# A change to a kernel

A Trainium2 kernel in raw Bass. Each change is traced through the code before it is run; then its result is given, and at the end why.

## The inputs

From the reference program:

~~~python
kernel_name = 'mk_cond_resid_d4_seqx_r4_4c448d'
~~~

The reference program's inputs, by name, type and shape:

~~~text
x: float32 [4, 512, 256]
itok_B_0_8: int32 [4]
itok_B_0_7: int32 [4]
itok_B_0_2: int32 [4]
L0_cond_W1: float32 [10, 256, 64]
L0_cond_b1: float32 [10, 64]
L0_cond_W2: float32 [10, 64, 256]
L0_cond_b2: float32 [10, 256]
L0_cond_gamma: float32 [10, 256]
L0_cond_beta: float32 [10, 256]
L1_cond_weight: float32 [8, 256, 256]
L1_cond_bias: float32 [8, 256]
L2_cond_expert_wi: float32 [4, 256, 1024]
L2_cond_expert_wo: float32 [4, 1024, 256]
L2_cond_share_wi: float32 [3, 256, 1024]
L2_cond_share_wo: float32 [3, 1024, 256]
L2_cond_gate_vecs: float32 [3, 4]
L2_cond_gate_w1: float32 [1024, 256]
L2_cond_gate_w2: float32 [256, 4]
L3_cond_W1: float32 [256, 64]
L3_cond_b1: float32 [64]
L3_cond_v: float32 [64]
~~~

## The kernel

This version passes the check below. Parts that the changes do not touch are left out, as marked.

~~~python
from contextlib import ExitStack
import concourse.bass as bass
from concourse import mybir
ALU = mybir.AluOpType
ACT = mybir.ActivationFunctionType
AX = mybir.AxisListType
F32 = mybir.dt.float32
F32R = mybir.dt.float32r
BF16 = mybir.dt.bfloat16
I32 = mybir.dt.int32
P = 128
NEG = -1e30
LN_EPS = 1e-5
GATE_TEMP = 0.1
class Steps:
    def __init__(self, sem, names, first=0):
        self.sem, self.names, self.first = sem, names.split(), first
    def at(self, i, name):
        return i * len(self.names) + (self.names.index(name) + 1 - self.first * len(self.names))
# ... lines 20 to 25 left out
):
    B, S, D = x.shape
    KD = D // P
    R = S // P
    A = L0_W1.shape[2]
# ... lines 31 to 40 left out
    NT = L2_gate_vecs.shape[0]
    NE = L2_gate_vecs.shape[1]
    assert PAIRS % RING == 0 and HALVES % 2 == 0 and HP == 2
    A_SLOT = dict(xT=22, hid=24, subj_w=25, adapt=26, stats=27, xb=28, norm=28, normT=30, x1_hi=31, x1_lo=33, y=34, base=37)
    GATE_PART = 38
    C_SLOT = dict(gate=1, logits=2, gates=3, comb=3, x3_split=5, rows=6, val=8, att=8, scores=10, prefix=11, suffix=12,
                  max=13, arg=14, exp=14, prob_hi=15, prob_lo=15, out=20)
# ... lines 48 to 54 stand in the diff
        def psum(name, shape):
            return ctx.enter_context(nc.psum_tensor(name, shape, F32))
        def sem(name):
            return ctx.enter_context(nc.semaphore(name))
        ident = sb("ident", [P, P])
        ones = sb("ones", [P, P])
        rel_sign = sb("rel_sign", [P, R, S], BF16)
        jcol_i = sb("jcol_i", [P, R], I32)
        jcol = sb("jcol", [P, 2, R])
        zeros = sb("zeros", [P, S], BF16)
        half_pow = sb("half_pow", [P, R])
        type_bc_i = sb("type_bc_i", [P, B], I32)
# ... lines 67 to 87 left out
        w1_hi = sb("w1_hi", [P, KD, A], F32R)
        w1_lo = sb("w1_lo", [P, KD, A], F32R)
        w2 = sb("w2", [A + 1, D])
        w2_hi = sb("w2_hi", [A + 1, D], F32R)
        w2_lo = sb("w2_lo", [A + 1, D], F32R)
        b1 = sb("b1", [A, 1])
        gamma = sb("gamma", [P, KD])
        beta = sb("beta", [P, KD])
        subj_w = sb("subj_w", [P, KD, D])
        subj_wT_hi = sb("subj_wT_hi", [P, KD, D], F32R)
        subj_wT_lo = sb("subj_wT_lo", [P, KD, D], F32R)
        subj_b = sb("subj_b", [P, KD])
        xbT = sb("xbT", [P, KD, S])
# ... lines 101 to 111 left out
        opT_hi = sb("opT_hi", [P, KD, S], F32R)
        opT_lo = sb("opT_lo", [P, KD, S], F32R)
# ... lines 114 to 143 left out
        prob = sb("prob", [P, R, S])
# ... lines 145 to 152 left out
        ps_net = psum("ps_net", [P, 2, KD, S])
        ps_side = psum("ps_side", [P, 2, S])
        types_in, small_in, gate_in = sem("types_in"), sem("small_in"), sem("gate_in")
        x0_in = [sem("x0_in0"), sem("x0_in1")]
        x_in, w1_in, a_in, subj_in, out_stored = sem("x_in"), sem("w1_in"), sem("a_in"), sem("subj_in"), sem("out_stored")
        raw_in = [sem("raw_in0"), sem("raw_in1")]
        zeros_ready, const_ready, const_step, rel_ready, att_w_ready = (
            sem("zeros_ready"), sem("const_ready"), sem("const_step"), sem("rel_ready"), sem("att_w_ready"))
        par_step, par_exp_done, par_l2_ready = sem("par_step"), sem("par_exp_done"), sem("par_l2_ready")
        x2_hi_ready, x2_lo_ready = sem("x2_hi_ready"), sem("x2_lo_ready")
        w_hi_ready, w_lo_ready = sem("w_hi_ready"), sem("w_lo_ready")
        hid_done, hid_hi_ready, hid_lo_ready = sem("hid_done"), sem("hid_hi_ready"), sem("hid_lo_ready")
        net_chunk_done = sem("net_chunk_done")
        evac_act, evac_dve, base_ready = sem("evac_act"), sem("evac_dve"), sem("base_ready")
        a_pe = Steps(sem("a_pe"), "xT0 xT1 hid subj_wT adapt0 adapt1 normT0 normT1 y0 y1", 1)
        a_act = Steps(sem("a_act"), "xhi0 xhi1 hid subj_w_hi x1hi0 x1hi1", 1)
# ... lines 169 to 179 stand in the diff
                                    "val_hi val_lo prefix suffix max1 max2 max3 "
                                    "arg0 arg1 arg2 phi0 plo0 phi1 phi2 plo2 phi3 plo3 "
                                    "den0 rden0 out0 out1 den1 rden1 out2 out3")
        c_pool = Steps(sem("c_pool"), "arg3 plo1")
        e_pe = Steps(sem("e_pe"), "gate_h logits rows0 att0 rows1 att1 score_row score_col out0 out1 out2 out3")
        e_act = Steps(sem("e_act"), "last0 gate_exp gated0 gated1 gated2 x3hi0 x3hi1 att0 rows0 att1 rows1 val_hi score_col max0 exp0 exp1 exp2 exp3 late0 late1 late2 late3")
        e_dve = Steps(sem("e_dve"), "par mask gate_h gate_max gate_rec gates comb0 comb1 comb2 comb3 last1 ones x3lo0 x3lo1 "
# ... lines 187 to 189 left out
        e_pool = Steps(sem("e_pool"), "comb0 comb1 comb2 val_lo arg3 plo1 late0 late1 late2 late3")
        block = ctx.enter_context(nc.Block())
        def f32(ap):
            return ap.bitcast(F32)
        def c_steps(i, final):
            return (e_pe, e_act, e_dve, e_pool, 0) if final else (c_pe, c_act, c_dve, c_pool, i)
        def score_banks(final):
            return (ps_net[:, 1, 0], ps_net[:, 1, 1]) if final else (ps_side[:, 1], ps_side[:, 0])
# ... lines 198 to 201 left out
        def rows_half(h):
            return slice(h * HS, (h + 1) * HS)
# ... lines 204 to 220 left out
        def _(sp):
# ... lines 222 to 224 left out
            def load_params(i):
# ... lines 226 to 228 left out
                with nc.allow_non_contiguous_dma(reason="a few vectors, one element to a partition"):
                    sp.dma_start(w1[:], L0_W1[la].rearrange("o (k p) a -> p (o k) a", p=P)).then_inc(w1_in, 16)
                    sp.dma_start(b1[:], L0_b1[la].rearrange("o a -> a o")).then_inc(w1_in, 16)
                    sp.dma_start(w2[0:A], L0_W2[la].rearrange("o a d -> (o a) d")).then_inc(a_in, 16)
                    sp.dma_start(w2[A:A + 1], L0_b2[la]).then_inc(a_in, 16)
                    sp.dma_start(gamma[:], L0_gamma[la].rearrange("o (k p) -> p (o k)", p=P)).then_inc(a_in, 16)
                    sp.dma_start(beta[:], L0_beta[la].rearrange("o (k p) -> p (o k)", p=P)).then_inc(a_in, 16)
                    sp.dma_start(subj_w[:], L1_weight[su].rearrange("o (k p) d -> p (o k) d", p=P)).then_inc(subj_in, 16)
                    sp.dma_start(subj_b[:], L1_bias[su].rearrange("o (k p) -> p (o k)", p=P)).then_inc(subj_in, 16)
# ... lines 238 to 257 left out
            def batch(b, first, last):
                kind = sp.value_load(type_row[0:1, bass.ds(b, 1)], min_val=0, max_val=NT - 1)
                for h in range(HALVES):
                    if not (first and h == 0):
                        load_half(b, h, kind)
                    if h == 4 and not last:
                        if first:
                            sp.wait_ge(p_dve.sem, p_dve.at(0, "x2T1"))
                        else:
                            sp.wait_ge(a_dve.sem, a_dve.at(b, "x2T1"))
# ... lines 268 to 272 left out
            for h in range(2):
                rows = slice(h * R // 2, (h + 1) * R // 2)
                sp.dma_start(x_rows[:, rows], x[0:1, rows_half(h)].rearrange("o (r p) d -> p (o r) d", p=P)).then_inc(x0_in[h], 16)
# ... lines 276 to 287 left out
        def _(pe):
# ... lines 289 to 306 left out
            def transpose_subj(bank):
                for k in range(KD):
                    for o in range(KD):
                        c = k * D + o * P
                        last = nc.tensor.transpose(bank[:, c:c + P], subj_w[:, o, k * P:(k + 1) * P], ident[:])
                return last
# ... lines 313 to 318 left out
            def stage_a(slot, i, after_c):
# ... lines 320 to 328 left out
                if slot == A_SLOT["subj_w"]:
                    pe.wait_ge(subj_in, 32 * (i + 1))
                    pe.wait_ge(a_dve.sem, a_dve.at(i, "xlo1"))
                    transpose_subj(ps_side[:, 1]).then_inc(a_pe.sem, 1)
                if slot == A_SLOT["hid"]:
                    pe.wait_ge(a_act.sem, a_act.at(i, "xhi1"))
                    pe.wait_ge(a_dve.sem, a_dve.at(i, "xlo0"))
                    pe.wait_ge(a_pool.sem, a_pool.at(i, "w1_lo"))
                    product(ps_side[0:A, 0], [(w1_hi[:, k], w1_lo[:, k], opT_hi[:, k], opT_lo[:, k]) for k in range(KD)],
                            (a_dve.sem, a_dve.at(i, "xlo1"))).then_inc(a_pe.sem, 1)
                if slot == A_SLOT["adapt"]:
                    for t in range(2):
                        if t == 0:
                            pe.wait_ge(a_pool.sem, a_pool.at(i, "w2_lo"))
                            pe.wait_ge(a_dve.sem, a_dve.at(i, "hid_lo"))
                        else:
                            pe.wait_ge(a_dve.sem, a_dve.at(i, "subj_w_lo"))
                        adapt_half(ps_side[:, t], t).then_inc(a_pe.sem, 1)
                if 0 <= slot - A_SLOT["normT"] < KD:
                    k = slot - A_SLOT["normT"]
                    pe.wait_ge(a_dve.sem, a_dve.at(i, "norm"))
                    for r in range(R):
                        last = nc.tensor.transpose(ps_side[:, k, r * P:(r + 1) * P], norm[:, r, k * P:(k + 1) * P], ident[:])
                    last.then_inc(a_pe.sem, 1)
                if 0 <= slot - A_SLOT["y"] < KD:
                    o = slot - A_SLOT["y"]
                    pe.wait_ge(a_act.sem, a_act.at(i, "x1hi0"))
                    product(ps_side[:, o], [(subj_wT_hi[:, k, o * P:(o + 1) * P], subj_wT_lo[:, k, o * P:(o + 1) * P],
                                             opT_hi[:, k], opT_lo[:, k]) for k in range(KD)],
                            (a_dve.sem, a_dve.at(i, "x1lo1")), (a_act.sem, a_act.at(i, "x1hi1"))).then_inc(a_pe.sem, 1)
            def prologue():
                warm = ps_net[:, 1, 1]
                pe.wait_ge(zeros_ready, 1)
                keep_warm(WARM_XT, warm)
                pe.wait_ge(const_ready, 2)
                for h in range(2):
                    pe.wait_ge(x0_in[h], 16)
                    transpose_half(ps_side[:, h], x_rows, h).then_inc(p_pe.sem, 1)
                keep_warm(WARM_HID, warm)
                for h in range(2):
                    rows = rows_half(h)
                    pe.wait_ge(p_act.sem, p_act.at(0, f"xhi{h}"))
# ... lines 371 to 392 stand in the diff
                                       [(subj_wT_hi[:, k, cols], subj_wT_lo[:, k, cols], opT_hi[:, k, rows], opT_lo[:, k, rows]) for k in range(KD)],
                                       (p_dve.sem, p_dve.at(0, f"x1lo{h}")))
                    last.then_inc(p_pe.sem, 1)
            def keep_warm(n, bank):
                for _ in range(n):
                    mm(bank, zeros[:, 0:P], zeros[:], start=True, stop=True)
            def nets_in_sbuf(i, nets):
                pe.wait_ge(evac_act, NG * i + nets)
                pe.wait_ge(evac_dve, NG * i + nets)
            def gate_terms(first_net, end_net):
                if first_net == 0:
                    pe.wait_ge(gate_in, 32)
                for o in range(KD):
                    for c in range(first_net * KD, end_net * KD):
                        last = mm(ps_side[:, 0, o:o + 1], gate_w1[:, c, o * P:(o + 1) * P], netT[:, c // KD, c % KD, 0:1],
                                  start=(o == 0 and c == 0), stop=(c == NG * KD - 1), skip_group_check=True)
                return last
            def gate_logits():
                for o in range(KD):
                    last = mm(ps_side[:, 1, 0:NG], gate_h[:, o], gate_w2[:, o], start=(o == 0), stop=(o == KD - 1))
                return last
            def transpose_rows(t):
                for r in (2 * t, 2 * t + 1):
                    for k in range(KD):
                        c = (r % 2) * D + k * P
                        last = nc.tensor.transpose(ps_side[:, t, c:c + P], x3T[:, k, r * P:(r + 1) * P], ident[:])
# ... lines 419 to 561 left out
            def batch(b, first, last):
                for q in range(SLOTS):
# ... lines 564 to 568 left out
                    if q == (END_GATE_PART if last else GATE_PART):
                        if not last:
                            pe.wait_ge(a_dve.sem, a_dve.at(b + 1, "x2T0"))
# ... lines 572 to 592 left out
        def _(act):
            fn = nc.scalar.activation
            def stage_a(slot, i, after_c):
                if 0 <= slot - A_SLOT["xT"] < KD:
# ... lines 597 to 600 left out
                    fn(opT_hi[:, k], ps_side[:, k], ACT.Copy).then_inc(a_act.sem, 1)
                if slot == A_SLOT["hid"]:
                    act.wait_ge(a_pe.sem, a_pe.at(i, "hid"))
                    fn(hT[:], ps_side[0:A, 0], ACT.Relu, bias=b1[:]).then_inc(a_act.sem, 1)
                if slot == A_SLOT["subj_w"]:
                    act.wait_ge(a_pe.sem, a_pe.at(i, "subj_wT"))
                    fn(subj_wT_hi[:].rearrange("p k d -> p (k d)"), ps_side[:, 1], ACT.Copy).then_inc(a_act.sem, 1)
                if 0 <= slot - A_SLOT["x1_hi"] < KD:
                    k = slot - A_SLOT["x1_hi"]
                    act.wait_ge(a_dve.sem, a_dve.at(i, f"x1T{k}"))
                    fn(opT_hi[:, k], x1T[:, k], ACT.Copy).then_inc(a_act.sem, 1)
            def stage_c(slot, i):
                if slot == C_SLOT["logits"]:
                    act.wait_ge(c_dve.sem, c_dve.at(i, "gate_max"))
                    fn(gate_e[:], ps_side[:, 1, 0:NG], ACT.Exp, bias=neg_gmax[:], accum_out=gate_sum[:]).then_inc(c_act.sem, 1)
                if slot == C_SLOT["x3_split"]:
                    for k in range(KD):
                        act.wait_ge(c_dve.sem, c_dve.at(i, f"comb{k}3"))
                        fn(opT_hi[:, k], x3T[:, k], ACT.Copy).then_inc(c_act.sem, 1)
# ... lines 620 to 623 left out
                if slot == C_SLOT["att"]:
                    act.wait_ge(c_pe.sem, c_pe.at(i, "att"))
                    fn(attT[:], ps_side[0:A, 0], ACT.Tanh, bias=att_b[:]).then_inc(c_act.sem, 1)
                attention(slot, i, False)
            def attention(slot, i, final):
                pe_s, act_s, dve_s, pool_s, n = c_steps(i, final)
                if slot == C_SLOT["scores"]:
                    act.wait_ge(pe_s.sem, pe_s.at(n, "score_col"))
                    fn(score_col[:], score_banks(final)[1][:, 0:R], ACT.Copy).then_inc(act_s.sem, 1)
                if slot == C_SLOT["suffix"]:
                    act.wait_ge(dve_s.sem, dve_s.at(n, "prefix"))
                    fn(max_row[:], prefix_max[:, 1:S + 1], ACT.Identity, bias=c_buffers(final)[0][:, 3:4]).then_inc(act_s.sem, 1)
                if 0 <= slot - C_SLOT["exp"] < R:
# ... lines 637 to 640 left out
                    fn(prob[:, l], prob[:, l], ACT.Exp, bias=score_col[:, l:l + 1]).then_inc(act_s.sem, 1)
            def copy_rows(t, dst):
                return fn(dst[:, 2 * t:2 * t + 2].rearrange("p r d -> p (r d)"), ps_side[:, t], ACT.Copy)
            def last_gates(slot):
                if slot == END_GATE - 1:
                    act.wait_ge(net_chunk_done, (B - 1) * SLOTS + HALF0_END + 1)
                    fn(netT[:, NG - 1, :, 0:HS], ps_net[:, (NETS - 1) % 2, 0].rearrange("p (k s) -> p k s", k=KD), ACT.Copy).then_inc(e_act.sem, 1)
                if slot == END_GATE:
                    act.wait_ge(e_dve.sem, e_dve.at(0, "gate_max"))
                    fn(gate_e[:], ps_side[:, 1, 0:NG], ACT.Exp, bias=neg_gmax[:], accum_out=gate_sum[:]).then_inc(e_act.sem, 1)
                if slot == END_GATE + 1:
                    act.wait_ge(e_dve.sem, e_dve.at(0, "gates"))
                    for n in range(NG - 1):
                        half = netT[:, n, :, rows_half(1)]
                        fn(half, half, ACT.Copy, scale=gates[:, n:n + 1]).then_inc(e_act.sem, 1)
            def last_rows():
                _, x3_end, vh, _ = c_buffers(True)
                for h in range(2):
                    act.wait_ge(e_dve.sem, e_dve.at(0, "last1" if h else "comb3"))
                    fn(opT_hi[:, :, rows_half(h)], x3T[:, :, rows_half(h)], ACT.Copy).then_inc(e_act.sem, 1)
                for h in range(2):
                    act.wait_ge(e_pe.sem, e_pe.at(0, f"att{h}"))
                    fn(attT[:, rows_half(h)], ps_hid[0:A, h, 0:HS], ACT.Tanh, bias=att_b[:]).then_inc(e_act.sem, 1)
# ... lines 664 to 666 left out
                fn(vh[:, :, 0:D], x3_end[:], ACT.Copy).then_inc(e_act.sem, 1)
            def split_weights(b, p, free):
                w, half = p % RING, p // HP
                act.wait_ge(raw_in[half % 2], 32 * ((HALVES // 2) * b + half // 2 + 1))
                if free:
                    act.wait_ge(net_chunk_done, b * SLOTS + 2 * (p - RING) + 2)
                c = slice((p % HP) * 2 * P, (p % HP + 1) * 2 * P)
                fn(wi_hi[:, w], raw_wi[:, half % 2, :, c], ACT.Copy)
                fn(wo_hi[:, w], raw_wo[:, half % 2, 2 * (p % HP):2 * (p % HP) + 2], ACT.Copy).then_inc(w_hi_ready, 1)
            def split_x2(b):
                for k in range(KD):
                    act.wait_ge(a_dve.sem, a_dve.at(b, f"x2T{k}"))
                    fn(x2T_hi[:, k], next_x2T[:, k], ACT.Copy).then_inc(x2_hi_ready, 1)
            def evacuate(b, net):
# ... lines 681 to 688 left out
                if net >= 2:
                    fn(netT[:, net - 1, 0], ps_net[:, net % 2, 0], ACT.Copy).then_inc(evac_act, 1)
            def batch(b, first, last):
                for q in range(SLOTS):
# ... lines 693 to 695 left out
                    fn(hid_hi[:, q % 2], ps_hid[:, q % 2], ACT.Relu).then_inc(hid_hi_ready, 1)
                    if first and q == 0:
                        act.wait_ge(par_step, 2)
                        fn(gate_prob[:], gate_prob[:], ACT.Exp, scale=1.0 / GATE_TEMP).then_inc(par_exp_done, 1)
                    p = pair_to_split(q, last)
                    if p is not None and p < PAIRS:
                        split_weights(b, p, not (first and p < RING))
                    elif p is not None:
                        split_weights(b + 1, p - PAIRS, True)
# ... lines 705 to 716 left out
            def halves(bank):
                return bank.rearrange("p (k s) -> p k s", k=KD)
            kind = act.value_load(type_id.rearrange("(o b) -> o b", o=1)[0:1, 0:1], min_val=0, max_val=NT - 1)
            for h in range(2):
                act.wait_ge(p_pe.sem, p_pe.at(0, f"xT{h}"))
                fn(opT_hi[:, :, rows_half(h)], halves(ps_side[:, h]), ACT.Copy).then_inc(p_act.sem, 1)
            e, cols = bass.ds(kind, 1), slice(0, F // 2)
            act.dma_start(raw_wi[:, 0], L2_expert_wi[e, :, cols].rearrange("o (k p) f -> p (o k) f", p=P)).then_inc(raw_in[0], 16)
            act.dma_start(raw_wo[:, 0], L2_expert_wo[e, cols].rearrange("o (c p) d -> p (o c) d", p=P)).then_inc(raw_in[0], 16)
# ... lines 726 to 733 stand in the diff
            with nc.allow_non_contiguous_dma(reason="two vectors, one element to a partition"):
                act.dma_start(att_b[:], L3_b1.rearrange("(a o) -> a o", o=1)).then_inc(small_in, 16)
                act.dma_start(att_v[:], L3_v.rearrange("(a o) -> a o", o=1)).then_inc(small_in, 16)
            act.dma_start(att_w[:], L3_W1.rearrange("(k p) a -> p k a", p=P)).then_inc(small_in, 16)
# ... lines 738 to 747 stand in the diff
            split_weights(0, 2, False)
            batch(0, True, False)
            with act.Fori(1, B - 1) as b:
                batch(b, False, False)
            batch(B - 1, False, True)
            last_rows()
            for q in range(SLOTS):
                attention(q, B - 1, True)
            for t in range(R):
                act.wait_ge(e_dve.sem, e_dve.at(0, "late_rden"))
                fn(norm[:, t], out_bank(t, "late")[:, 0:D], ACT.Copy, scale=rden_late[:, t:t + 1]).then_inc(e_act.sem, 1)
        @block.vector
        def _(dve):
            v = nc.vector
            def stage_a(slot, i):
                def here(name):
                    dve.wait_ge(a_dve.sem, a_dve.at(i, name))
                if slot == A_SLOT["xT"]:
                    dve.wait_ge(w1_in, 32 * (i + 1))
                    v.tensor_copy(w1_hi[:], w1[:]).then_inc(a_dve.sem, 1)
                if 0 <= slot - A_SLOT["xT"] < KD:
                    k = slot - A_SLOT["xT"]
                    dve.wait_ge(a_act.sem, a_act.at(i, f"xhi{k}"))
                    v.tensor_tensor(opT_lo[:, k], ps_side[:, k], f32(opT_hi[:, k]), ALU.subtract).then_inc(a_dve.sem, 1)
                if slot == A_SLOT["xT"] + 1:
                    dve.wait_ge(a_in, 64 * (i + 1))
                    v.tensor_copy(w2_hi[:], w2[:]).then_inc(a_dve.sem, 1)
                if slot == A_SLOT["hid"]:
# ... lines 776 to 778 left out
                    v.tensor_tensor(hT_lo[0:A], hT[:], f32(hT_hi[0:A]), ALU.subtract).then_inc(a_dve.sem, 1)
                if slot == A_SLOT["subj_w"]:
                    dve.wait_ge(a_act.sem, a_act.at(i, "subj_w_hi"))
                    v.tensor_tensor(subj_wT_lo[:].rearrange("p k d -> p (k d)"), ps_side[:, 1],
                                    f32(subj_wT_hi[:].rearrange("p k d -> p (k d)")), ALU.subtract).then_inc(a_dve.sem, 1)
                if slot == A_SLOT["adapt"]:
                    for t in range(2):
                        dve.wait_ge(a_pe.sem, a_pe.at(i, f"adapt{t}"))
                        rows = slice(2 * t, 2 * t + 2)
                        v.tensor_tensor(norm[:, rows].rearrange("p r d -> p (r d)"), ps_side[:, t],
                                        x_rows[:, rows].rearrange("p r d -> p (r d)"), ALU.add).then_inc(a_dve.sem, 1)
                if slot == A_SLOT["stats"]:
                    here("sum1")
                    norm_steps(slice(0, R), here, lambda ins: ins.then_inc(a_dve.sem, 1))
                if slot == A_SLOT["xb"]:
                    here("xlo1")
                    for k in range(KD):
                        v.scalar_tensor_tensor(out=xbT[:, k], in0=f32(opT_hi[:, k]), scalar=beta[:, k:k + 1], in1=f32(opT_lo[:, k]),
                                               op0=ALU.add, op1=ALU.add).then_inc(a_dve.sem, 1)
                if slot == A_SLOT["norm"]:
                    dve.wait_ge(a_pool.sem, a_pool.at(i, "rstd"))
                    for r in range(R):
                        last = v.tensor_scalar(norm[:, r], norm[:, r], mean[:, r:r + 1], rstd[:, r:r + 1], ALU.subtract, ALU.mult)
                    last.then_inc(a_dve.sem, 1)
                if 0 <= slot - A_SLOT["normT"] < KD:
                    k = slot - A_SLOT["normT"]
                    dve.wait_ge(a_pe.sem, a_pe.at(i, f"normT{k}"))
                    here(f"xb{k}")
                    v.scalar_tensor_tensor(out=x1T[:, k], in0=ps_side[:, k], scalar=gamma[:, k:k + 1], in1=xbT[:, k],
                                           op0=ALU.mult, op1=ALU.add).then_inc(a_dve.sem, 1)
                if slot == A_SLOT["x1_lo"]:
                    here("x1T1")
                    for k in range(KD):
                        dve.wait_ge(a_act.sem, a_act.at(i, f"x1hi{k}"))
                        v.tensor_tensor(opT_lo[:, k], x1T[:, k], f32(opT_hi[:, k]), ALU.subtract).then_inc(a_dve.sem, 1)
                if 0 <= slot - A_SLOT["y"] < KD:
                    k = slot - A_SLOT["y"]
                    dve.wait_ge(a_pe.sem, a_pe.at(i, f"y{k}"))
                    v.scalar_tensor_tensor(out=next_x2T[:, k], in0=ps_side[:, k], scalar=subj_b[:, k:k + 1], in1=x1T[:, k],
                                           op0=ALU.add, op1=ALU.add).then_inc(a_dve.sem, 1)
            def make_mask(i, final):
                _, _, dve_s, _, n = c_steps(i, final)
# ... lines 821 to 827 stand in the diff
                if part == 0:
                    dve.wait_ge(pe_s.sem, pe_s.at(n, "gate_h"))
                    for o in range(KD):
                        last = v.tensor_scalar(gate_h[:, o], ones[:], ps_side[:, 0, o:o + 1], 0.0, ALU.mult, ALU.max)
                    last.then_inc(dve_s.sem, 1)
                if part == 1:
                    dve.wait_ge(pe_s.sem, pe_s.at(n, "logits"))
                    v.tensor_reduce(neg_gmax[:], ps_side[:, 1, 0:NG], AX.X, ALU.max, negate=True).then_inc(dve_s.sem, 1)
                if part == 2:
# ... lines 837 to 839 left out
                    v.tensor_scalar(gates[:], gate_e[:], gate_rec[:, 0:1], None, ALU.mult).then_inc(dve_s.sem, 1)
                    dve.wait_ge(dve_s.sem, dve_s.at(n, "gates"))
                    dve.wait_ge(base_ready, i + 1)
            def last_gates(slot):
# ... lines 844 to 850 left out
                for n in {END_GATE: (0,), END_GATE + 1: (1, 2), END_GATE + 2: (3,)}.get(slot, ()):
# ... lines 852 to 854 left out
                    v.scalar_tensor_tensor(out=half, in0=netT[:, n, :, rows_half(0)], scalar=gates[:, n:n + 1], in1=half,
                                           op0=ALU.mult, op1=ALU.add).then_inc(e_dve.sem, 1)
            def last_rows():
# ... lines 858 to 860 left out
                v.scalar_tensor_tensor(out=half, in0=ps_net[:, (NETS - 1) % 2, 1].rearrange("p (k s) -> p k s", k=KD),
                                       scalar=gates[:, NG - 1:NG], in1=half, op0=ALU.mult, op1=ALU.add).then_inc(e_dve.sem, 1)
# ... lines 863 to 865 left out
                for h in range(2):
                    dve.wait_ge(e_act.sem, e_act.at(0, f"x3hi{h}"))
                    v.tensor_tensor(opT_lo[:, :, rows_half(h)], x3T[:, :, rows_half(h)], f32(opT_hi[:, :, rows_half(h)]), ALU.subtract).then_inc(e_dve.sem, 1)
            def stage_c(slot, i):
                def here(name):
                    dve.wait_ge(c_dve.sem, c_dve.at(i, name))
# ... lines 872 to 878 left out
                if 0 <= slot - C_SLOT["comb"] < 2:
                    for n in (2 * (slot - C_SLOT["comb"]), 2 * (slot - C_SLOT["comb"]) + 1):
                        for k in range(KD):
                            if n > 0:
                                here(f"comb{k}{n - 1}")
                            v.scalar_tensor_tensor(out=x3T[:, k], in0=netT[:, n, k], scalar=gates[:, n:n + 1], in1=x3T[:, k],
                                                   op0=ALU.mult, op1=ALU.add).then_inc(c_dve.sem, 1)
                if slot == C_SLOT["x3_split"]:
                    for k in range(KD):
                        dve.wait_ge(c_act.sem, c_act.at(i, f"x3hi{k}"))
                        v.tensor_tensor(opT_lo[:, k], x3T[:, k], f32(opT_hi[:, k]), ALU.subtract).then_inc(c_dve.sem, 1)
                if slot == C_SLOT["val"]:
# ... lines 891 to 893 left out
                    v.tensor_tensor(val_lo[:, :, 0:D], x3_rows[:], f32(val_hi[:, :, 0:D]), ALU.subtract).then_inc(c_dve.sem, 1)
                attention(slot, i, False)
            def attention(slot, i, final):
# ... lines 897 to 899 left out
                def here(name):
                    dve.wait_ge(dve_s.sem, dve_s.at(m, name))
# ... lines 902 to 906 left out
                if slot == C_SLOT["max"]:
                    dve.wait_ge(act_s.sem, act_s.at(m, "max0"))
                    for n, (side, c) in enumerate([(prefix_max[:, 0:S], 5), (suffix_max[:, 0:S], 4), (suffix_max[:, 1:S + 1], 5)]):
                        here(f"max{n}" if n else "suffix")
                        v.scalar_tensor_tensor(out=max_row[:], in0=side, scalar=par_c[:, c:c + 1], in1=max_row[:],
                                               op0=ALU.add, op1=ALU.max).then_inc(dve_s.sem, 1)
                if slot == C_SLOT["arg"]:
                    here("max3")
                    for l in range(R - 1):
                        v.tensor_tensor(prob[:, l], mask[:, l], max_row[:], ALU.subtract).then_inc(dve_s.sem, 1)
                if 0 <= slot - C_SLOT["prob_hi"] < R:
# ... lines 918 to 921 left out
                    v.tensor_copy(prob_hi[:, l], prob[:, l]).then_inc(dve_s.sem, 1)
                    if l != 1:
                        here(f"phi{l}")
                        v.tensor_tensor(prob_lo[:, l], prob[:, l], f32(prob_hi[:, l]), ALU.subtract).then_inc(dve_s.sem, 1)
# ... lines 926 to 931 left out
            def output(n, i, mode):
# ... lines 933 to 942 left out
                for t in tiles:
                    v.scalar_tensor_tensor(out=out_rows[:, t], in0=out_bank(t, mode)[:, 0:D], scalar=rden[:, t:t + 1], in1=x3_c[:, t],
                                           op0=ALU.mult, op1=ALU.add).then_inc(dve_s.sem, 1)
            step = [0]
            def link(ins):
                step[0] += 1
                ins.then_inc(par_step, 1)
                dve.wait_ge(par_step, step[0])
            def parameters(slot):
# ... lines 952 to 958 left out
                if slot == 1:
# ... lines 960 to 962 left out
                    for t in range(NT):
                        ins = v.tensor_scalar(gate_prob[:, t * NE:(t + 1) * NE], gate_prob[:, t * NE:(t + 1) * NE],
                                              gv_sum[:, t:t + 1], None, ALU.mult)
                    link(ins)
                if slot == 2:
                    dve.wait_ge(types_in, 16)
                    link(v.tensor_copy(type_bc[:], type_bc_i[:]))
                    for t in range(NT):
                        ins = v.tensor_scalar(onehot[:, :, t], type_bc[:], float(t), None, ALU.is_equal)
                    link(ins)
                if slot == 3:
                    for e in range(2):
                        diag = gate_prob[:, e:e + (NT - 1) * (NE + 1) + 1:NE + 1]
                        for t in range(NT):
                            ins = v.tensor_scalar(pick[:, :, t], onehot[:, :, t], diag[:, t:t + 1], None, ALU.mult)
                        link(ins)
                        link(v.tensor_reduce(par_v[:, :, e:e + 1], pick[:], AX.X, ALU.add))
                if slot == 4:
                    v.tensor_tensor(par_v[:, :, 2], onehot[:, :, 1], onehot[:, :, 0], ALU.subtract)
                    for t in range(NT):
                        ins = v.tensor_scalar(par_v[:, :, 3 + t], onehot[:, :, t], -NEG, NEG, ALU.mult, ALU.add)
                    link(ins)
                if slot in (5, 6):
                    dve.wait_ge(rel_ready, 1)
                    for r in (2 * (slot - 5), 2 * (slot - 5) + 1):
                        cnt = par_v[:, :, 6 + r]
# ... lines 989 to 994 stand in the diff
                done(last)
                here("stats")
                v.tensor_tensor(mean[:, rows], stats[:, rows, 1], stats[:, rows, 4], ALU.add)
                v.tensor_tensor(mean_gap[:, rows], stats[:, rows, 1], stats[:, rows, 4], ALU.subtract)
                done(v.tensor_tensor(var_eps[:, rows], stats[:, rows, 2], stats[:, rows, 5], ALU.add))
                here("sums")
                v.tensor_scalar(mean[:, rows], mean[:, rows], 0.5, None, ALU.mult)
                v.scalar_tensor_tensor(out=mean_gap[:, rows], in0=mean_gap[:, rows], scalar=0.25, in1=mean_gap[:, rows], op0=ALU.mult, op1=ALU.mult)
                done(v.tensor_scalar(var_eps[:, rows], var_eps[:, rows], 1.0 / D, LN_EPS, ALU.mult, ALU.add))
                here("mean")
                done(v.tensor_tensor(var_eps[:, rows], var_eps[:, rows], mean_gap[:, rows], ALU.add))
            def prologue():
                def here(name):
                    dve.wait_ge(p_dve.sem, p_dve.at(0, name))
                def done(ins):
                    ins.then_inc(p_dve.sem, 1)
                def halves(bank):
                    return bank.rearrange("p (k s) -> p k s", k=KD)
                def add_x(h):
                    dve.wait_ge(p_pe.sem, p_pe.at(0, f"adapt{h}"))
                    t = slice(2 * h, 2 * h + 2)
                    done(v.tensor_tensor(norm[:, t].rearrange("p r d -> p (r d)"), ps_net[:, 0, h], x_rows[:, t].rearrange("p r d -> p (r d)"), ALU.add))
                    here(f"sum{h}")
                def statistics(h):
                    norm_steps(slice(2 * h, 2 * h + 2), lambda name: here(f"{name}{h}"), done)
                def normalise(h):
                    dve.wait_ge(p_pool.sem, p_pool.at(0, f"rstd{h}"))
# ... lines 1022 to 1035 stand in the diff
                    done(last)
                def x1_lo(h):
                    rows = rows_half(h)
                    dve.wait_ge(p_act.sem, p_act.at(0, f"x1hi{h}"))
                    done(v.tensor_tensor(opT_lo[:, :, rows], x1T[:, :, rows], f32(opT_hi[:, :, rows]), ALU.subtract))
                def add_y(h):
                    dve.wait_ge(p_pe.sem, p_pe.at(0, f"y{h}"))
                    for k in range(KD):
                        last = v.scalar_tensor_tensor(out=next_x2T[:, k, rows_half(h)], in0=halves(ps_hid[:, h])[:, k], scalar=subj_b[:, k:k + 1],
                                                      in1=x1T[:, k, rows_half(h)], op0=ALU.add, op1=ALU.add)
                    done(last)
                def x2_lo(h):
                    rows = rows_half(h)
                    dve.wait_ge(x2_hi_ready, h + 1)
                    v.tensor_tensor(x2T_lo[:, :, rows], next_x2T[:, :, rows], f32(x2T_hi[:, :, rows]), ALU.subtract).then_inc(x2_lo_ready, 1)
                dve.wait_ge(w1_in, 32)
                done(v.tensor_copy(w1_hi[:], w1[:]))
                for h in range(2):
                    dve.wait_ge(p_act.sem, p_act.at(0, f"xhi{h}"))
                    done(v.tensor_tensor(opT_lo[:, :, rows_half(h)], halves(ps_side[:, h]), f32(opT_hi[:, :, rows_half(h)]), ALU.subtract))
                dve.wait_ge(a_in, 64)
                done(v.tensor_copy(w2_hi[:], w2[:]))
                for h in range(2):
                    rows = rows_half(h)
                    dve.wait_ge(p_act.sem, p_act.at(0, f"hid{h}"))
                    done(v.tensor_copy(hT_hi[0:A, rows], hT[:, rows]))
                    here(f"hhi{h}")
                    done(v.tensor_tensor(hT_lo[0:A, rows], hT[:, rows], f32(hT_hi[0:A, rows]), ALU.subtract))
# ... lines 1064 to 1078 stand in the diff
                x2_lo(0)
                add_y(1)
                x2_lo(1)
            def split_x2(b):
                for k in range(KD):
                    dve.wait_ge(x2_hi_ready, KD * b + k + 1)
                    v.tensor_tensor(x2T_lo[:, k], next_x2T[:, k], f32(x2T_hi[:, k]), ALU.subtract).then_inc(x2_lo_ready, 1)
            def evacuate(b, net):
                dve.wait_ge(net_chunk_done, b * SLOTS + (net + 1) * CH)
                if net == 1:
                    dve.wait_ge(evac_act, NG * b + 1)
                    both = netT[:, 0].rearrange("p k s -> p (k s)")
                    v.scalar_tensor_tensor(out=both, in0=ps_net[:, 1].rearrange("p k s -> p (k s)"), scalar=par_l2[:, 1:2], in1=both,
                                           op0=ALU.mult, op1=ALU.add).then_inc(evac_dve, 1)
                if net >= 2:
                    v.tensor_copy(netT[:, net - 1, 1], ps_net[:, net % 2, 1]).then_inc(evac_dve, 1)
            def batch(b, first, last):
                for q in range(SLOTS):
                    dve.wait_ge(hid_hi_ready, b * SLOTS + q + 1)
                    v.scalar_tensor_tensor(out=hid_lo[:, q % 2], in0=ps_hid[:, q % 2], scalar=0.0, in1=f32(hid_hi[:, q % 2]),
                                           op0=ALU.max, op1=ALU.subtract).then_inc(hid_lo_ready, 1)
# ... lines 1100 to 1140 left out
        def _(pool):
            g = nc.gpsimd
            def stage_a(slot, i):
                if slot == A_SLOT["xT"]:
                    pool.wait_ge(a_dve.sem, a_dve.at(i, "w1_hi"))
                    g.tensor_tensor(w1_lo[:], w1[:], f32(w1_hi[:]), ALU.subtract).then_inc(a_pool.sem, 1)
                    pool.wait_ge(a_dve.sem, a_dve.at(i, "w2_hi"))
                    g.tensor_tensor(w2_lo[:], w2[:], f32(w2_hi[:]), ALU.subtract).then_inc(a_pool.sem, 1)
# ... lines 1149 to 1151 left out
            def attention(slot, i, final):
                _, _, dve_s, pool_s, n = c_steps(i, final)
                if slot == C_SLOT["arg"]:
                    pool.wait_ge(dve_s.sem, dve_s.at(n, "max3"))
                    g.tensor_tensor(prob[:, R - 1], mask[:, R - 1], max_row[:], ALU.subtract).then_inc(pool_s.sem, 1)
                if slot == C_SLOT["prob_lo"] + 1:
                    l = 1
                    pool.wait_ge(dve_s.sem, dve_s.at(n, f"phi{l}"))
                    g.tensor_tensor(prob_lo[:, l], prob[:, l], f32(prob_hi[:, l]), ALU.subtract).then_inc(pool_s.sem, 1)
            def last_rows():
                pool.wait_ge(base_ready, B)
                half = x3T[:, :, rows_half(1)]
                for n in range(NG - 1):
# ... lines 1165 to 1167 left out
                    g.tensor_tensor(half, netT[:, n, :, rows_half(1)], half, ALU.add).then_inc(e_pool.sem, 1)
                _, x3_end, vh, vl = c_buffers(True)
                pool.wait_ge(e_act.sem, e_act.at(0, "val_hi"))
                g.tensor_tensor(vl[:, :, 0:D], x3_end[:], f32(vh[:, :, 0:D]), ALU.subtract).then_inc(e_pool.sem, 1)
            def split_weights(b, p):
                w, half = p % RING, p // HP
                pool.wait_ge(w_hi_ready, b * PAIRS + p + 1)
                c = slice((p % HP) * 2 * P, (p % HP + 1) * 2 * P)
                t = slice(2 * (p % HP), 2 * (p % HP) + 2)
                g.tensor_tensor(wi_lo[:, w], raw_wi[:, half % 2, :, c], f32(wi_hi[:, w]), ALU.subtract)
                g.tensor_tensor(wo_lo[:, w], raw_wo[:, half % 2, t], f32(wo_hi[:, w]), ALU.subtract).then_inc(w_lo_ready, 1)
            def batch(b, first, last):
                for q in range(SLOTS):
                    p = pair_to_split(q, last)
                    if p is not None and p < PAIRS:
                        split_weights(b, p)
                    elif p is not None:
                        split_weights(b + 1, p - PAIRS)
# ... lines 1186 to 1189 left out
                    if q == (END_BASE if last else A_SLOT["base"]):
# ... lines 1191 to 1193 left out
                        g.tensor_tensor(x3T[:], f32(x2T_hi[:]), f32(x2T_lo[:]), ALU.add).then_inc(base_ready, 1)
# ... lines 1195 to 1199 left out
            g.iota(jcol_i[:], pattern=[[P, R]], base=0, channel_multiplier=1).then_inc(const_ready, 1)
            pool.wait_ge(const_ready, 3)
            pool.wait_ge(p_dve.sem, p_dve.at(0, "w1_hi"))
            g.tensor_tensor(w1_lo[:], w1[:], f32(w1_hi[:]), ALU.subtract).then_inc(p_pool.sem, 1)
            pool.wait_ge(p_dve.sem, p_dve.at(0, "w2_hi"))
            g.tensor_tensor(w2_lo[:], w2[:], f32(w2_hi[:]), ALU.subtract).then_inc(p_pool.sem, 1)
            for h in range(2):
# ... lines 1207 to 1212 stand in the diff
            g.tensor_copy(att_v_bc[:], att_v[:].to_broadcast([A, P]))
            g.tensor_copy(att_w_hi[:], att_w[:]).then_inc(att_w_ready, 1)
            pool.wait_ge(att_w_ready, 1)
            g.tensor_tensor(att_w_lo[:], att_w[:], f32(att_w_hi[:]), ALU.subtract).then_inc(att_w_ready, 1)
            rel = prob[:].bitcast(I32)
# ... lines 1218 to 1225 stand in the diff
            batch(B - 1, False, True)
            last_rows()
            for q in range(SLOTS):
                attention(q, B - 1, True)
            for t in range(R):
                pool.wait_ge(e_act.sem, e_act.at(0, f"late{t}"))
                g.tensor_tensor(norm[:, t], norm[:, t], x3_rows[:, t], ALU.add).then_inc(e_pool.sem, 1)
# ... lines 1233 to 1254 left out
~~~

## The check

Each version is built for the chip and then run in the instruction-level simulator with its race detector on. The run must end, and the outputs must be finite and agree with the reference within bounds. A version can fail by a data race, a semaphore race, a deadlock, NaN or inf, wrong values, a read of memory that it has not written, or a refusal by the build. The simulator fills memory that was never written with NaN and refuses most reads of bytes that still belong to an earlier tile.

## Change 1, to the kernel above

~~~diff
--- before.py
+++ after.py
@@ -48,7 +48,7 @@
     HS = S // 2
     HALF0_END = SLOTS - CH // 2 - 1
     END_BASE, END_GATE_PART, END_GATE = SLOTS // 2 + 2, HALF0_END, HALF0_END + 2
-    WARM_XT, WARM_HID, WARM_ADAPT, WARM_NORM, WARM_Y, WARM_OUT = 10, 4, 4, 18, 4, 8
+    WARM_XT, WARM_HID, WARM_ADAPT, WARM_SUBJ, WARM_NORM, WARM_Y, WARM_OUT = 10, 2, 3, 5, 2, 6, 8
     with ExitStack() as ctx:
         def sb(name, shape, dt=F32):
             return ctx.enter_context(nc.sbuf_tensor(name, shape, dt))
@@ -169,11 +169,11 @@
         a_dve = Steps(sem("a_dve"), "w1_hi xlo0 xlo1 w2_hi hid_hi hid_lo subj_w_lo sum0 sum1 stats sums mean var_eps "
                                     "xb0 xb1 norm x1T0 x1T1 x1lo0 x1lo1 x2T0 x2T1", 1)
         a_pool = Steps(sem("a_pool"), "w1_lo w2_lo rstd", 1)
-        p_pe = Steps(sem("p_pe"), "xT0 xT1 hid0 hid1 subj_wT adapt0 adapt1 normT0 normT1 y0 y1")
-        p_act = Steps(sem("p_act"), "xhi0 xhi1 hid0 hid1 subj_w_hi x1hi0 x1hi1")
-        p_dve = Steps(sem("p_dve"), "w1_hi xlo0 xlo1 w2_hi hhi0 hlo0 hhi1 hlo1 sum0 stats0 sums0 mean0 var_eps0 sum1 subj_w_lo "
-                                    "stats1 sums1 mean1 var_eps1 norm0 xb0 x1T0 norm1 x1lo0 xb1 x1T1 x1lo1 x2T0 x2T1")
-        p_pool = Steps(sem("p_pool"), "w1_lo w2_lo rstd0 rstd1")
+        p_pe = Steps(sem("p_pe"), "xT0 xT1 hid0 hid1 adapt0 adapt1 subj_wT normT0 normT1 y0 y1")
+        p_act = Steps(sem("p_act"), "xhi0 xhi1 hid0 hid1 xb0 xb1 subj_w_hi subj_w x1hi0 x1hi1")
+        p_dve = Steps(sem("p_dve"), "w1_hi xlo0 xlo1 w2_hi hhi0 hlo0 hhi1 hlo1 sum0 stats0 sums0 mean0 var_eps0 sum1 norm0 "
+                                    "stats1 sums1 mean1 var_eps1 x1T0 norm1 x1lo0 x1T1 x1lo1 x2T0 x2T1")
+        p_pool = Steps(sem("p_pool"), "w1_lo w2_lo rstd0 rstd1 subj_w_lo")
         c_pe = Steps(sem("c_pe"), "gate_h logits rows0 rows1 att score_row score_col out0 out1 out2 out3")
         c_act = Steps(sem("c_act"), "gate_exp x3hi0 x3hi1 rows0 rows1 att score_col max0 exp0 exp1 exp2 exp3")
         c_dve = Steps(sem("c_dve"), "par mask gate_h gate_max gate_rec gates comb00 comb10 comb01 comb11 comb02 comb12 comb03 comb13 x3lo0 x3lo1 "
@@ -371,22 +371,24 @@
                     pe.wait_ge(p_pool.sem, p_pool.at(0, "w1_lo"))
                     product(ps_hid[0:A, h, 0:HS], [(w1_hi[:, k], w1_lo[:, k], opT_hi[:, k, rows], opT_lo[:, k, rows]) for k in range(KD)],
                             (p_dve.sem, p_dve.at(0, f"xlo{h}"))).then_inc(p_pe.sem, 1)
-                pe.wait_ge(subj_in, 32)
-                transpose_subj(ps_net[:, 1, 0]).then_inc(p_pe.sem, 1)
                 keep_warm(WARM_ADAPT, warm)
                 for h in range(2):
                     pe.wait_ge(p_pool.sem, p_pool.at(0, "w2_lo"))
                     pe.wait_ge(p_dve.sem, p_dve.at(0, f"hlo{h}"))
                     adapt_half(ps_net[:, 0, h], h).then_inc(p_pe.sem, 1)
+                keep_warm(WARM_SUBJ, warm)
+                pe.wait_ge(subj_in, 32)
+                transpose_subj(ps_net[:, 1, 0]).then_inc(p_pe.sem, 1)
                 keep_warm(WARM_NORM, warm)
                 for h in range(2):
                     pe.wait_ge(p_dve.sem, p_dve.at(0, f"norm{h}"))
+                    pe.wait_ge(p_act.sem, p_act.at(0, f"xb{h}"))
                     transpose_half(ps_side[:, h], norm, h).then_inc(p_pe.sem, 1)
                 keep_warm(WARM_Y, warm)
                 for h in range(2):
                     rows = rows_half(h)
                     pe.wait_ge(p_act.sem, p_act.at(0, f"x1hi{h}"))
-                    pe.wait_ge(p_dve.sem, p_dve.at(0, "subj_w_lo"))
+                    pe.wait_ge(p_pool.sem, p_pool.at(0, "subj_w_lo"))
                     for o in range(KD):
                         cols = slice(o * P, (o + 1) * P)
                         last = product(ps_hid[:, h, o * HS:(o + 1) * HS],
@@ -726,8 +728,14 @@
             for h in range(2):
                 act.wait_ge(p_pe.sem, p_pe.at(0, f"hid{h}"))
                 fn(hT[:, rows_half(h)], ps_hid[0:A, h, 0:HS], ACT.Relu, bias=b1[:]).then_inc(p_act.sem, 1)
+            act.wait_ge(a_in, 64)
+            for h in range(2):
+                for k in range(KD):
+                    last = fn(xbT[:, k, rows_half(h)], halves(ps_side[:, h])[:, k], ACT.Identity, bias=beta[:, k:k + 1])
+                last.then_inc(p_act.sem, 1)
             act.wait_ge(p_pe.sem, p_pe.at(0, "subj_wT"))
             fn(subj_wT_hi[:].rearrange("p k d -> p (k d)"), ps_net[:, 1, 0], ACT.Copy).then_inc(p_act.sem, 1)
+            fn(prob[:, 0], ps_net[:, 1, 0], ACT.Copy).then_inc(p_act.sem, 1)
             act.wait_ge(subj_in, 32)
             act.dma_start(type_bc_i[:], type_id.rearrange("(o b) -> o b", o=1).to_broadcast([P, B])).then_inc(types_in, 16)
             act.dma_start(gate_vecs[:], L2_gate_vecs.rearrange("(o t) e -> o (t e)", o=1).to_broadcast([P, NT * NE])).then_inc(small_in, 16)
@@ -738,10 +746,10 @@
             act.dma_start(gate_w2[:], L2_gate_w2.rearrange("(k p) g -> p k g", p=P)).then_inc(gate_in, 16)
             act.dma_start(gate_w1[:], L2_gate_w1.rearrange("(c p) d -> p c d", p=P)).then_inc(gate_in, 16)
             split_weights(0, 0, False)
-            split_weights(0, 1, False)
             for h in range(2):
                 act.wait_ge(p_dve.sem, p_dve.at(0, f"x1T{h}"))
                 fn(opT_hi[:, :, rows_half(h)], x1T[:, :, rows_half(h)], ACT.Copy).then_inc(p_act.sem, 1)
+            split_weights(0, 1, False)
             for h in range(2):
                 act.wait_ge(p_dve.sem, p_dve.at(0, f"x2T{h}"))
                 fn(x2T_hi[:, :, rows_half(h)], next_x2T[:, :, rows_half(h)], ACT.Copy).then_inc(x2_hi_ready, 1)
@@ -821,7 +829,6 @@
                 par_c = c_buffers(final)[0]
                 v.tensor_copy(par_c[:], par[:, bass.ds(i * NPAR, NPAR)]).then_inc(dve_s.sem, 1)
                 dve.wait_ge(dve_s.sem, dve_s.at(n, "par"))
-                dve.wait_ge(rel_ready, 1)
                 v.tensor_scalar(mask[:], rel_sign[:], par_c[:, 2:3], NEG, ALU.is_equal, ALU.mult).then_inc(dve_s.sem, 1)
             def gate_chain(part, i, final):
                 pe_s, act_s, dve_s, _, n = c_steps(i, final)
@@ -989,6 +996,9 @@
                         link(v.tensor_scalar(cnt, onehot[:, :, 0], jcol[:, 0, r:r + 1], None, ALU.mult))
                         link(v.scalar_tensor_tensor(out=cnt, in0=onehot[:, :, 1], scalar=jcol[:, 1, r:r + 1], in1=cnt, op0=ALU.mult, op1=ALU.add))
                         link(v.scalar_tensor_tensor(out=cnt, in0=onehot[:, :, 2], scalar=float(S - 1), in1=cnt, op0=ALU.mult, op1=ALU.add))
+                if 7 <= slot < 7 + R:
+                    r = slot - 7
+                    link(v.tensor_scalar(rel_sign[:, r], prob[:, r].bitcast(I32), 1.0, -1.0, ALU.min, ALU.max))
             def norm_steps(rows, here, done):
                 for r in range(rows.start, rows.stop):
                     last = v.bn_stats(stats[:, r], norm[:, r])
@@ -1022,14 +1032,9 @@
                     for r in (2 * h, 2 * h + 1):
                         last = v.tensor_scalar(norm[:, r], norm[:, r], mean[:, r:r + 1], rstd[:, r:r + 1], ALU.subtract, ALU.mult)
                     done(last)
-                def shift(h):
-                    for k in range(KD):
-                        last = v.scalar_tensor_tensor(out=xbT[:, k, rows_half(h)], in0=f32(opT_hi[:, k, rows_half(h)]), scalar=beta[:, k:k + 1],
-                                                      in1=f32(opT_lo[:, k, rows_half(h)]), op0=ALU.add, op1=ALU.add)
-                    done(last)
                 def add_norm(h):
                     dve.wait_ge(p_pe.sem, p_pe.at(0, f"normT{h}"))
-                    here(f"xb{h}")
+                    dve.wait_ge(p_act.sem, p_act.at(0, f"xb{h}"))
                     for k in range(KD):
                         last = v.scalar_tensor_tensor(out=x1T[:, k, rows_half(h)], in0=halves(ps_side[:, h])[:, k], scalar=gamma[:, k:k + 1],
                                                       in1=xbT[:, k, rows_half(h)], op0=ALU.mult, op1=ALU.add)
@@ -1064,15 +1069,11 @@
                 add_x(0)
                 statistics(0)
                 add_x(1)
-                dve.wait_ge(p_act.sem, p_act.at(0, "subj_w_hi"))
-                done(v.tensor_tensor(subj_wT_lo[:].rearrange("p k d -> p (k d)"), ps_net[:, 1, 0], f32(subj_wT_hi[:].rearrange("p k d -> p (k d)")), ALU.subtract))
+                normalise(0)
                 statistics(1)
-                normalise(0)
-                shift(0)
                 add_norm(0)
                 normalise(1)
                 x1_lo(0)
-                shift(1)
                 add_norm(1)
                 x1_lo(1)
                 add_y(0)
@@ -1207,6 +1208,9 @@
                 rows = slice(2 * h, 2 * h + 2)
                 pool.wait_ge(p_dve.sem, p_dve.at(0, f"var_eps{h}"))
                 g.tensor_tensor(rstd[:, rows], var_eps[:, rows], half_pow[:, rows], ALU.pow).then_inc(p_pool.sem, 1)
+            pool.wait_ge(p_act.sem, p_act.at(0, "subj_w"))
+            g.tensor_tensor(subj_wT_lo[:].rearrange("p k d -> p (k d)"), prob[:, 0], f32(subj_wT_hi[:].rearrange("p k d -> p (k d)")),
+                            ALU.subtract).then_inc(p_pool.sem, 1)
             for p in range(AHEAD):
                 split_weights(0, p)
             pool.wait_ge(small_in, 64)
@@ -1218,8 +1222,7 @@
             g.iota(rel, pattern=[[-P, R], [1, S]], base=0, channel_multiplier=-1).then_inc(const_ready, 1)
             pool.wait_ge(const_ready, 4)
             g.tensor_scalar(jcol[:, 0], jcol_i[:], 1.0, None, ALU.add)
-            g.tensor_scalar(jcol[:, 1], jcol_i[:], -1.0, float(S), ALU.mult, ALU.add)
-            g.tensor_scalar(rel_sign[:], rel, 1.0, -1.0, ALU.min, ALU.max).then_inc(rel_ready, 1)
+            g.tensor_scalar(jcol[:, 1], jcol_i[:], -1.0, float(S), ALU.mult, ALU.add).then_inc(rel_ready, 1)
             batch(0, True, False)
             with pool.Fori(1, B - 1) as b:
                 batch(b, False, False)
~~~

### Trace

1. Hunks in order.
- Constants: WARM_SUBJ is added, seven names and seven values.
- Step names: p_pe and p_dve are reordered, and p_act and p_pool gain names.
- PE: the subj transpose into `ps_net[:, 1, 0]` moves behind adapt. normT gains a wait on `xb{h}`. y waits on p_pool `subj_w_lo`.
- ACT: xbT is made from `ps_side[:, h]` plus beta, and a second copy of the subj bank goes to `prob[:, 0]`. `split_weights(0, 1)` moves behind x1hi.
- DVE: `make_mask` loses the rel_ready wait. `parameters` gains slots 7 to 10, which write rel_sign from prob. `shift` goes, `add_norm` waits on ACT, subj_w_lo leaves, and normalise(0) moves up.
- Pool: gains the subj_wT_lo subtract into p_pool, loses rel_sign, and rel_ready moves to the `jcol[:, 1]` instruction.

2. Do the step names match issue order?
- PE issues xT0 xT1 hid0 hid1 adapt0 adapt1 subj_wT normT0 normT1 y0 y1, so subj_wT is 7 and y1 is 11, as listed.
- ACT issues xhi0 xhi1 (1, 2), hid0 hid1 (3, 4), xb0 xb1 (one increment per h, on the k=1 instruction: 5, 6), subj_w_hi 7, subj_w 8, x1hi0 and x1hi1 9 and 10. This agrees.
- Pool issues w1_lo, w2_lo, rstd0, rstd1, then subj_w_lo at 5. This agrees.

3. DVE has 8 steps through hlo1. add_x(0) is sum0 at 9; statistics(0) makes four increments (stats, sums, mean, var_eps) to 13; add_x(1) is sum1 at 14; normalise(0) is norm0 at 15; statistics(1) runs 16 to 19; then x1T0 20, norm1 21, x1lo0 22, x1T1 23, x1lo1 24, x2T0 25, x2T1 26. The string lists `sum1 norm0 stats1 sums1 mean1 var_eps1 x1T0 norm1 x1lo0 x1T1 x1lo1 x2T0 x2T1`. No name is off by one.

4. ACT reads `halves(ps_side[:, h])[:, k]` for xb. Can DVE still be reading that bank for xlo{h}? The Trainium skill's PSUM page makes even two reads from different engines in one bank and quadrant a collision. ACT has already waited on p_pe hid0 and hid1, and `product(..., (p_dve.sem, p_dve.at(0, f"xlo{h}")))` carries the xlo{h} wait before PE finishes hid{h}. So both xlo reads have completed before xb0 starts. The overwriter is normT into `ps_side[:, h]`, held by `pe.wait_ge(p_act.sem, p_act.at(0, f"xb{h}"))`. While xb1 reads bank 1, PE may write normT0 in bank 0 and DVE may read bank 0: different banks.

5. Value and operands of xbT: bank h is laid out k, s with HS columns, which is how xhi and xlo view it, so xbT equals x plus beta, what hi + beta + lo gave. beta is one of the four a_in loads (w2, b2, gamma, beta: 64), and `act.wait_ge(a_in, 64)` precedes the reads. ACT may read PSUM and take a [P,1] bias. `halves` is defined above in the same function. The consumer `add_norm` waits on `xb{h}`.

6. With `shift` removed, do any of its orderings go missing? It read opT_hi and opT_lo on DVE; before x1hi and x1_lo rewrite them, the remaining prologue readers are PE's hid products and DVE's xlo. ACT's x1hi follows ACT's hid waits. DVE's x1_lo follows its own waits on p_act hid0 and hid1, which mean the PE reads are over. Both rewrites are ordered.

7. The subj bank: PE writes `ps_net[:, 1, 0]`. Keep-warm uses `ps_net[:, 1, 1]` and adapt uses `ps_net[:, 0, h]`, other banks. ACT reads it twice behind `subj_wT`; DVE no longer touches it. Might net 1 of batch 0 overwrite it during ACT's second read? PE's y waits on p_pool subj_w_lo, which waits on p_act subj_w (8), the second copy's increment. PE then proceeds in order, so the bank is free.

8. Pool's new subtract reads `prob[:, 0]` ([P, S]) against subj_wT_hi flattened (KD*D, the width the ACT copy already needs), writing float32r. All three are SBUF, legal for Pool. Count 8 means ACT's step 7 is done too, by ScalarE's strict FIFO. Value: the fp32 copy minus hi, the former formula.

9. Outside attention, prob has three uses now: ACT's scratch, Pool's iota through `rel`, and DVE's rel_sign. The iota follows the subtract on Pool, and `pool.wait_ge(att_w_ready, 1)` stands between them on the increment of a Pool instruction behind the subtract, so the read precedes the rewrite. ACT's write is ordered before the subtract by `subj_w`. Iota completion is `pool.wait_ge(const_ready, 4)`, ahead of both jcol instructions, and rel_ready fires on the second of these. A core reaches jcol[:, 1] only after its jcol[:, 0], so rel_ready covers both columns and the iota.

10. DVE slots 7 to 10: r = 0, 1, 2, 3, each reading `prob[:, r].bitcast(I32)`. The wait `dve.wait_ge(rel_ready, 1)` stands in slots 5 and 6, earlier on the same queue. min/max by 1 and -1 gives the same signs, into bf16. `link` waits for each one, so after slot 10 rel_sign is fully written and seen. par_step increments beyond earlier ones cannot disturb ACT's `par_step, 2`.

11. Could something overwrite prob before slot 10? Its writers are `arg` (DVE for l below 3; Pool for 3 behind `max3`) and exp, all in attention; Pool's write depends on a DVE step later than the reads.

12. Does make_mask still find rel_sign written, without its rel_ready wait? It is on DVE, so queue order plus link's wait suffices if it is called after slot 10 and if `parameters` is called for slots 7 to 10. The call sites are in lines left out, and the diff does not alter them. make_mask also needs `par`, whose entries are finished in slots 5 and 6, so a late call is implied but slots 7 to 10 are not proved by printed lines.

13. Is there a cycle? Pool's rstd1 needs var_eps1; DVE's statistics(1) follows normalise(0), which needs rstd0, already issued ahead on Pool. Pool's subj_w_lo needs ACT 8, needing PE 7, needing adapt1 and subj_in, none depending on Pool past w2_lo. PE's normT0 needs norm0 and xb0. ACT's x1hi needs x1T, needing normT and rstd. `split_weights(0, 1)` after x1hi only delays Pool's later pair; p order 0, 1, 2 keeps w_hi_ready's meaning. No loop forms.

14. Parameter reload for batch 1 waits on p_dve x2T1: that implies y1, hence subj_w_lo, x1T1, xb1. The overwritten beta, gamma and subj_w have lost their readers, and the later DVE rewrite of subj_wT_lo is behind x2T as well.

15. Weighing: no fault is found in the printed lines. The riskiest new access is ACT's xb read of `ps_side[:, h]`, closed by the hid wait that implies xlo and by PE's new `xb{h}` wait. The remaining doubt is the unseen calls of `parameters` and `make_mask`. A pass is expected.

Verdict before the run: it passes the check (chance of passing: 87 in 100).

### Result

The version passed the check.

## Why change 1 passed

A near version failed with a data race:

~~~text
PsumBankConflict: PSUM bank conflict (core 0): PE WRITE(ps_side) and the earlier Activation READ(ps_side) both use PSUM bank 6, partitions 0-31, and nothing orders them: the earlier instruction is Activation instruction #8 and engine PE is only synchronized with Activation instructions through #6.
Prior Instruction I-3331 : ACT Activation out=[dt.float32@xbT_set+512:[[1024, 128], [1, 256]]] in=[dt.float32@ps_side_set+256:[[1024, 128], [1, 256]], dt.float32@beta_set+1:[[2, 128], [1, 1]], 1, 0] func=ActivationFunctionType.Identity  update:S[p_act]++1
[cut]
~~~

From that version to this one:

~~~diff
--- before.py
+++ after.py
@@ -383,4 +383,5 @@
                 for h in range(2):
                     pe.wait_ge(p_dve.sem, p_dve.at(0, f"norm{h}"))
+                    pe.wait_ge(p_act.sem, p_act.at(0, f"xb{h}"))
                     transpose_half(ps_side[:, h], norm, h).then_inc(p_pe.sem, 1)
                 keep_warm(WARM_Y, warm)
~~~

The easiest break is the new ACT read of `ps_side[:, h]` for `xbT`. PE then overwrites that bank with `transpose_half(ps_side[:, h], norm, h)`. What keeps it right is `pe.wait_ge(p_act.sem, p_act.at(0, f"xb{h}"))`.

The near version lacks only that line. Its `norm{h}` wait reaches back through DVE to adapt and the hid results, but not to `xb{h}`, which ACT runs separately. The message's reader has output `xbT_set+512` and input `ps_side_set+256`. With a row of 1024 elements, KD = 2 and S = 512, so this is k = 1 of h = 0, the instruction that increments `p_act` for xb0. PE is synchronized with ACT through #6 only, and the reader is #8. The message does not print the PE instruction; it is likely the normT0 transpose into the same bank.

The earlier DVE reader of the bank is closed as well: the `xlo{h}` wait inside the hid product precedes ACT's hid waits.

The rule comes from the message and the Trainium skill's PSUM page: two engines in one bank and quadrant must be ordered, and the chip does not arbitrate. The near version on a chip: not run.

The trace in hindsight. The forecast was right. Step 4 decided it: it named the normT overwrite of `ps_side[:, h]` and the added `xb{h}` wait, the very line the near version lacks. The recounts hold: norm0 is 15, x1T0 20, x1lo1 24 on p_dve, and subj_w is 8 on p_act.

Step 8 rightly leans on ScalarE FIFO: x1hi0 and x1hi1 raise the same semaphore, so without that order a count of eight would not prove step 7 finished. Steps 11, 12 and 14 rested partly on left-out lines: the attention waits, the calls of `parameters` and `make_mask`, and the `load_params` call. The pass settles step 12's doubt for this run: rel_sign was written before use.

To carry over. When work moves to another engine that now reads a PSUM bank, check that the next TensorE write to that bank and quadrant waits on that reader's own step, on a later compute instruction or a drain of its engine, or on a step that itself waited for the reader, since a wait on a parallel chain does not cover it.
